# A change to a kernel

A Trainium2 kernel in raw Bass. Each change is traced through the code before it is run; then its result is given, and at the end why.

## The inputs

The reference program's inputs, by name, type and shape:

~~~text
L0_attn_x: float32 [32, 256, 128]
L0_attn_wq: float32 [128, 1024]
L0_attn_wk_down: float32 [128, 64]
L0_attn_wv_down: float32 [128, 64]
L0_attn_wk_up: float32 [32, 128]
L0_attn_wv_up: float32 [32, 128]
L0_attn_wo: float32 [1024, 128]
L0_ffn_switch_w: float32 [128, 8]
L0_ffn_switch_b: float32 [8]
L0_ffn_w1: float32 [8, 128, 512]
L0_ffn_b1: float32 [8, 512]
L0_ffn_w2: float32 [8, 512, 128]
L0_ffn_b2: float32 [8, 128]
L1_attn_w_qkv: float32 [384, 128]
L1_attn_w_out: float32 [128, 128]
L1_attn_b_out: float32 [128]
L1_ffn_w_gate: int32 [384, 128]
L1_ffn_w_up: int32 [384, 128]
L1_ffn_w_down: int32 [128, 384]
L2_attn_ln_gamma: float32 [128]
L2_attn_ln_beta: float32 [128]
L2_attn_W_in: float32 [128, 512]
L2_attn_b_in: float32 [512]
L2_attn_conv_w: float32 [256, 3]
L2_attn_conv_b: float32 [256]
L2_attn_W_delta: float32 [256, 256]
L2_attn_b_delta: float32 [256]
L2_attn_W_out: float32 [256, 128]
L2_attn_b_out: float32 [128]
L2_ffn_W1: float32 [8, 512, 128]
L2_ffn_b1: float32 [8, 512]
L2_ffn_W2: float32 [8, 128, 512]
L2_ffn_b2: float32 [8, 128]
L3_attn_w_in: float32 [256, 128]
L3_attn_b_in: float32 [256]
L3_attn_w_a: float32 [128, 1, 32]
L3_attn_b_a: float32 [128]
L3_attn_w_b: float32 [128, 1, 32]
L3_attn_b_b: float32 [128]
L3_attn_w_out: float32 [128, 256]
L3_attn_b_out: float32 [128]
L3_ffn_wqkv: float32 [2, 128, 1536]
L3_ffn_q_scale: float32 [2, 64]
L3_ffn_k_scale: float32 [2, 64]
L3_ffn_wo: float32 [2, 512, 128]
L3_ffn_ln_g: float32 [2, 128]
L3_ffn_ln_b: float32 [2, 128]
L3_ffn_w1: float32 [2, 128, 682]
L3_ffn_b1: float32 [2, 682]
L3_ffn_w2: float32 [2, 341, 128]
L3_ffn_b2: float32 [2, 128]
~~~

## The kernel

This version passes the check below. Parts that the changes do not touch are left out, as marked.

~~~python
import itertools
from contextlib import ExitStack
import numpy as np
import concourse.bass as bass
from concourse import mybir
F32 = mybir.dt.float32
I32 = mybir.dt.int32
U32 = mybir.dt.uint32
BF16 = mybir.dt.bfloat16
ALU = mybir.AluOpType
ACT = mybir.ActivationFunctionType
AX = mybir.AxisListType
P = 128
B, T = 32, 256
N = B * T
C = 512
# ... lines 17 to 21 left out
HEADS, N_KV, LAT = 8, 2, 32
# ... lines 23 to 28 left out
TAPS3, DEPTH, DH, WINDOW, HID3 = 32, 2, 64, 64, 341
QKV = 3 * HEADS * DH
BLK = 32
class Step:
    def __init__(self, sem, by):
        self.sem, self.by, self.base, self.per = sem, by, by * PRIME, 0
        self.inc = (sem, by)
    def at(self, i, n=0):
        first = self.base + (n + 1) * self.by
        return (self.sem, i * (self.per * self.by) + first)
class Stage:
    def __init__(self, rounds, early=(), **per):
        self.rounds, self.early, self.per = rounds, early, per
    def __enter__(self):
        for name, per in self.per.items():
            STEPS[name].per = per
            STEPS[name].base += (name in self.early) * per * STEPS[name].by
    def __exit__(self, *_):
        for name, per in self.per.items():
            STEPS[name].base += self.rounds * per * STEPS[name].by
            STEPS[name].per = 0
STEPS = {}
NUMBER = []
COMPUTE = [
    "mean", "centered", "squared", "variance", "deviation", "logged", "scaled", "normed", "copied",
    "projected", "freed_act", "freed_dve", "scores", "masked", "rowmax", "exps", "turned", "turned_sb",
    "mixed", "rowsum", "widened", "attended", "table", "sumsq", "rnorm", "straight", "crossed", "rotated", "unit",
    "up", "act_a", "act_b", "gated", "down", "silu", "weighed", "added", "prep", "prep_sb",
# ... lines 57 to 63 stand in the diff
def cols(i, u, width, parts=2):
    return bass.ds(i * (parts * width) + u * width, width)
def build(nc, a, out):
# ... lines 67 to 90 left out
        ps = ctx.enter_context(nc.psum_tensor("banks", [P, 8, C], F32))
# ... lines 92 to 108 left out
def on_chip(nc, mem):
    NUMBER.append(len(NUMBER))
    return lambda name, *shape, dt=F32: mem.enter_context(nc.sbuf_tensor(f"{name}_{NUMBER[-1]}", list(shape), dt))
def bank(ps, n, *shape):
    size = int(np.prod(shape))
    v = ps[:, n, 0:size]
    if len(shape) == 1:
        return v
    names = "abc"[:len(shape)]
    return v.rearrange(f"p ({' '.join(names)}) -> p {' '.join(names)}", **dict(zip(names[1:], shape[1:])))
def start(nc, m, a):
    S = STEPS
    with nc.Block() as block:
# ... lines 122 to 126 left out
        def _(pool):
            pool.memset(m["ident"][:], 0.0).then_inc(S["g1"].sem, 1)
# ... lines 129 to 137 left out
            for qb in range(2):
                pool.affine_select(out=m["causal"][:, qb, :], in_=m["causal"][:, qb, :], compare_op=ALU.is_ge,
                                   fill=NEG, base=qb * P, pattern=[[-1, T]], channel_multiplier=1)
                last = pool.affine_select(out=m["band"][:, qb, :], in_=m["band"][:, qb, :], compare_op=ALU.is_ge,
# ... lines 142 to 150 left out
    S = STEPS
# ... lines 152 to 161 left out
    S = STEPS
    R = ROUNDS
    with ExitStack() as mem:
        gate = on_chip(nc, mem)("gate", P, 2, C)
        with Stage(R, silu=2, weighed=2, added=2), nc.Block() as block:
# ... lines 167 to 172 left out
                        act.wait_ge(S["first"].sem, PRIME)
# ... lines 174 to 184 left out
                        sp.wait_ge(S["first"].sem, PRIME)
# ... lines 186 to 188 left out
    S = STEPS
# ... lines 190 to 194 left out
def layer_norm(nc, ps, m, src, dst, affine=None, shifted=False):
    S, W = STEPS, 4
    R = N // (W * C)
    with ExitStack() as mem:
        buf = on_chip(nc, mem)
        xc, sq, sd = buf("ln_xc", P, W, C), buf("ln_sq", P, W, C), buf("ln_sd", P, W, C)
# ... lines 201 to 208 left out
        with Stage(R, mean=W, centered=W, squared=W, variance=W, logged=W, deviation=W, scaled=W, normed=W,
# ... lines 210 to 213 left out
                    pool.memset(hs[:], 0.0).then_inc(S["first"].sem, 1)
                    pool.wait_ge(S["first"].sem, S["first"].base + 1)
# ... lines 216 to 248 left out
            def _(dve):
                with dve.Fori(0, R) as i:
# ... lines 251 to 257 left out
                    for u in range(W):
# ... lines 259 to 264 left out
                        else:
                            dve.tensor_tensor(dst[:, cols(i, u, C, W)], xc[:, u], sd[:, u], ALU.mult)\
                                .then_inc(*S["normed"].inc)
# ... lines 268 to 274 left out
def shift_in(pool, dst, src, i, u, width, free, parts=2, first=None):
    S = STEPS
    seqs = width // T
    pool.wait_ge(*free)
    pool.wait_ge(S["first"].sem, PRIME)
    for b in range(seqs):
        at = (i * (parts * width) + u * width if first is None else first) + b * T
        pool.tensor_copy(dst[0:64, b, :], src[0:64, bass.ds(at, T)])
        last = pool.tensor_copy(dst[64:128, b, 1:T], src[64:128, bass.ds(at, T - 1)])
    last.then_inc(*S["copied"].inc)
# ... lines 285 to 299 left out
        buf = on_chip(nc, mem)
# ... lines 301 to 327 left out
        latent_attention(nc, ps, m, w, PAIRS // 2, PAIRS // 2, gather, [])
        gate_tokens(nc, ps, m, r, got)
def first_norm(nc, ps, m, a, r, w, rows, sorted_x):
# ... lines 331 to 337 stand in the diff
        load(nc, [(both[:, P:], a["L0_ffn_switch_w"]), (sb[:], a["L0_ffn_switch_b"].partition_broadcast(P))])
        later = [(wqt[:], a["L0_attn_wq"]), (wkut[:], a["L0_attn_wk_up"]), (wvut[:], a["L0_attn_wv_up"]),
                 (wo[:], a["L0_attn_wo"].rearrange("(h d) o -> d h o", d=P)),
                 (wkd[:], a["L0_attn_wk_down"]), (w["wvd"][:], a["L0_attn_wv_down"])]
        def tokens(c):
            return slice(c * C, (c + 1) * C)
        def tile_bank(c, k):
            return 4 + 2 * (c % 2) + k // 2, (k % 2) * (P + EXPERTS)
        with Stage(R, mean=1, centered=1, squared=1, variance=1, logged=1, deviation=1, normed=1, turned=1, turned_sb=1,
# ... lines 347 to 349 left out
                pool.tensor_copy(both[:, 0:P], m["ident"][:])
# ... lines 351 to 356 left out
                for k in range(TILES // 8 + 1):
                    sp.dma_start(tile_rows(sorted_x, 8 * k, 8), zeros[:]).then_inc(S["loaded"].sem, 16)
                sp.wait_ge(S["loaded"].sem, S["loaded"].base + 16 * (len(later) + TILES // 8 + 1))
# ... lines 360 to 414 stand in the diff
                        dve.tensor_copy(rows[:, 4 * n:4 * n + 4].rearrange("p (b k) d -> p b k d", b=2), got[:, :, :, 0:P])\
                            .then_inc(*S["turned_sb"].inc)
# ... lines 417 to 422 stand in the diff
            @block.tensor
            def _(pe):
                for h in range(HEADS):
                    pe.matmul(ps[:, 0, h * LAT:(h + 1) * LAT], wqt[:, h], wkut[:], start=True, stop=True)
                for h in range(HEADS):
# ... lines 428 to 431 left out
            def _(dve):
# ... lines 433 to 441 left out
                dve.tensor_copy(w["wv"][:], bank(ps, 1, 2, P)).then_inc(*S["prep_sb"].inc)
def latent_attention(nc, ps, m, w, first_pair, pairs, move, weights):
    S = STEPS
    W = 3 * P
    with ExitStack() as mem:
        buf = on_chip(nc, mem)
        wq, wk, wv, wvd, hide, one = (w[n] for n in ("wq", "wk", "wv", "wvd", "hide", "one"))
        xf = buf("xf", P, 2, T)
        qt, kt, v = buf("qt", P, 2, 2, T), buf("kt", P, 2, 2, T), buf("v_tok", P, 2, 2, N_KV * LAT)
        pr, nm, pt = buf("probs", P, 2, 2, W), buf("minus_max", P, 2, 2, 2), buf("probs_t", P, 4, 2, W)
# ... lines 452 to 454 left out
        def here(i, n, per):
            return there(i, n, per, pairs)
        def pe_scores(pe, i, j):
            u, c, s = j % 8 // 4, j % 4 // 2, j % 2
            pe.wait_ge(*S["exps"].at(i, j - 2))
            if j % 4 == 0:
                pe.wait_ge(*S["k_sb"].at(i, j // 4))
                pe.wait_ge(*S["q_sb"].at(i, j // 4))
# ... lines 463 to 471 left out
            mm.then_inc(*S["scores"].inc)
        def pe_turn(pe, i, j):
            pe.wait_ge(*S["exps"].at(i, j))
            pe.wait_ge(*S["turned_sb"].at(i, j - 1))
# ... lines 476 to 478 left out
            mm.then_inc(*S["turned"].inc)
        def pe_mix(pe, i, g):
            u, c = g % 4 // 2, g % 2
            pe.wait_ge(*S["turned_sb"].at(i, 2 * g + 1))
            pe.wait_ge(*S["v_sb"].at(i, g // 2))
            if c == 0:
                pe.wait_ge(*S["attended"].at(i, g // 2 - 1))
            for kb in range(2):
                for r in range(4):
                    mm = pe.matmul(ps[32 * r:32 * r + 32, 6, c * T + kb * P:(c + 1) * T], v[:, u, kb, c * LAT:(c + 1) * LAT],
                                   pt[:, (2 * g + r // 2) % 4, r % 2, kb * T:T + kb * P], start=(kb == 0), stop=(kb == 1))
            mm.then_inc(*S["mixed"].inc)
# ... lines 491 to 499 left out
        def pe_project(pe, i, n, w, name):
            for c in range(2):
                mm = pe.matmul(ps[:, 7, c * T:(c + 1) * T], w(c), xf[:, n % 2], start=True, stop=True)
            mm.then_inc(*S[name].inc)
# ... lines 504 to 515 left out
        with Stage(pairs, **names), Stage(1, moved0=TOK), nc.Block() as block:
# ... lines 517 to 563 left out
                            pool.tensor_copy(xf[:, u], m["xn"][:, at:at + T]).then_inc(*S["copied"].inc)
# ... lines 565 to 571 left out
            def _(act):
                act.preload_act_table_set("exp_and_others")
                def exps(i, j):
                    u, c, s = j % 8 // 4, j % 4 // 2, j % 2
                    act.wait_ge(*S["rowmax"].at(i, j))
                    act.wait_ge(*S["turned"].at(i, j - 2))
                    if j % 4 == 0:
                        act.wait_ge(*S["rowsum"].at(i, j // 4 - 2))
                    for e in range(2):
                        head = 4 * c + 2 * s + e
                        for qb in range(2):
                            span = slice(qb * P, P + qb * T)
                            last = act.activation(pr[:, j % 2, e, span], ps[:, 2 * s + e, span], ACT.Exp,
                                                  bias=nm[:, s, qb, e:e + 1], accum_out=sums[:, u, qb, head:head + 1])
                    last.then_inc(*S["exps"].inc)
# ... lines 587 to 608 left out
                                act.wait_ge(S["first"].sem, PRIME)
# ... lines 610 to 613 left out
            def _(dve):
                def rowmax(i, j):
# ... lines 616 to 639 left out
                            dve.tensor_copy(pt[:, (t - 1) % 4], ps[:, 4:6, 0:W]).then_inc(*S["turned_sb"].inc)
# ... lines 641 to 643 left out
                            dve.tensor_copy(kt[:, u], bank(ps, 7, 2, T)).then_inc(*S["k_sb"].inc)
# ... lines 645 to 649 left out
    S = STEPS
    E = EXPERTS
    with ExitStack() as mem:
        buf = on_chip(nc, mem)
# ... lines 654 to 656 left out
        before, ones = buf("before", P, P), buf("ones", P, E * TOK)
# ... lines 658 to 664 left out
        with Stage(1, v1=25, a1=1, m1=1), nc.Block() as block:
# ... lines 666 to 752 left out
    S = STEPS
    R, LAG = TILES // 8, 2
    with ExitStack() as mem:
        buf = on_chip(nc, mem)
# ... lines 757 to 759 left out
        with Stage(R, made, turned=2, copied=2, up=8, gated=8, act_a=8, down=8, added=8, g1=8, g2=8, fetched0=1,
                   fetched1=1, stored0=1, stored1=1), nc.Block() as block:
# ... lines 762 to 768 left out
                        sp.wait_ge(S["first"].sem, PRIME)
                        sp.dma_start(tile_rows(sorted_y, i * 8 + 4 * u, 4), ys[:, u]).then_inc(*S[f"stored{u}"].inc)
                        sp.wait_ge(*S["turned"].at(i, u - 1))
                        sp.wait_ge(S["first"].sem, PRIME)
# ... lines 773 to 816 left out
                        pool.wait_ge(S["first"].sem, PRIME)
# ... lines 818 to 824 left out
                act.wait_ge(S["first"].sem, PRIME)
# ... lines 826 to 866 left out
    S, R = STEPS, ROUNDS * 2
    with ExitStack() as mem:
        gate = on_chip(nc, mem)("gate", P, 2, C)
        with Stage(R, silu=1, turned=1, weighed=1, added=1), nc.Block() as block:
# ... lines 871 to 897 left out
                        dve.tensor_tensor(x, x, gate[:, (c - 1) % 2], ALU.add).then_inc(*S["added"].inc)
def linear_attention(nc, ps, m, a):
    S = STEPS
    with ExitStack() as mem:
        buf = on_chip(nc, mem)
# ... lines 903 to 909 left out
        with Stage(PAIRS, copied=2, projected=2, m1=2, m2=2, m3=2, m4=2, v1=2, v2=2, v3=2, v4=2, v5=2, v6=2, v7=2,
# ... lines 911 to 927 left out
                        pool.wait_ge(S["first"].sem, PRIME)
                        pool.tensor_copy(xf[:, u], m["xn"][:, cols(i, u, T)]).then_inc(*S["copied"].inc)
# ... lines 930 to 977 left out
                        act.wait_ge(S["first"].sem, PRIME)
# ... lines 979 to 981 left out
            def _(dve):
                dve.wait_ge(S["g5"].sem, S["g5"].base + 3)
                with dve.Fori(0, PAIRS) as i:
# ... lines 985 to 987 left out
                        dve.tensor_scalar(ks[:, u], k_ps, 0.0, None, ALU.min).then_inc(*S["v1"].inc)
# ... lines 989 to 992 left out
                    for u in range(2):
                        k_ps = bank(ps, u, 2, 2, P)[:, :, 0]
# ... lines 995 to 1016 left out
def integer_ffn(nc, ps, m, a):
    S, R = STEPS, ROUNDS
    FT = HID1 // P
    with ExitStack() as mem:
        buf = on_chip(nc, mem)
# ... lines 1022 to 1027 left out
        with Stage(R, up=2 * FT, act_a=2 * FT, gated=2 * FT, m1=2 * FT, silu=2, weighed=2, added=2), nc.Block() as block:
# ... lines 1029 to 1075 left out
def scan_mixer(nc, ps, m, a):
    S, R = STEPS, ROUNDS
    IT = INNER // P
    with ExitStack() as mem:
        buf = on_chip(nc, mem)
# ... lines 1081 to 1111 left out
        with Stage(R, FRONT, m4=2, v7=4, v8=4, v9=4, added=2, **{n: 4 for n in FRONT}), nc.Block() as block:
# ... lines 1113 to 1146 left out
            def _(act):
                act.preload_act_table_set("sigmoid_and_others")
                act.wait_ge(S["g5"].sem, S["g5"].base + 1)
                def front(i, k):
                    for q in range(IT):
# ... lines 1152 to 1154 left out
                        act.activation(vp[:, slot(k, q), :, TAPS2 - 1:], bank(ps, q, 2, T), ACT.Identity,
                                       bias=bin_[:, q:q + 1]).then_inc(*S["a1"].inc)
                    for q in range(IT):
# ... lines 1158 to 1160 left out
                        act.activation(gt[:, slot(k, q)], ps[:, 2 + q, :], ACT.Sigmoid,
                                       bias=bin_[:, IT + q:IT + q + 1]).then_inc(*S["a4"].inc)
# ... lines 1163 to 1207 left out
            def dve_scan(dve, i, u, q):
# ... lines 1209 to 1211 left out
                for b in range(2):
# ... lines 1213 to 1216 left out
                    last = dve.tensor_tensor_scan(sc[:, h, 1, back], dl[:, h, back], bb[:, h, back], 0.0,
# ... lines 1218 to 1245 left out
def grouped_ffn(nc, ps, m, a):
    S = STEPS
    R = GROUPS // 2
    IT = INTER // P
    with ExitStack() as mem:
        buf = on_chip(nc, mem)
# ... lines 1252 to 1255 left out
        with Stage(R, fetched0=4, fetched1=4, m1=2, v1=2, m2=4, silu=4, weighed=4, added=4), nc.Block() as block:
# ... lines 1257 to 1268 left out
                            sp.wait_ge(S["first"].sem, PRIME)
# ... lines 1270 to 1305 left out
                        dve.tensor_copy(wc[:, u], ps[:, u, 0:P]).then_inc(*S["v1"].inc)
# ... lines 1307 to 1312 left out
                        dve.tensor_tensor(x, x, gate[:, k % 2], ALU.add).then_inc(*S["added"].inc)
def conv_mixer(nc, ps, m, a):
    S = STEPS
    SEQS, K = 16, T // BLK
    R = B // SEQS
    ZS, OUTS = SEQS, SEQS // 2
    CS = C // (SEQS * K)
    SETS = BLK // CS
    with ExitStack() as mem:
        buf = on_chip(nc, mem)
# ... lines 1323 to 1342 left out
        W = 3 * BLK
# ... lines 1344 to 1352 left out
        with Stage(R, m1=ZS, a1=ZS, v1=ZS, m2=2 * SETS, v2=2 * SETS, a2=SETS, v3=SETS, v4=OUTS, m3=OUTS, a3=OUTS), \
# ... lines 1354 to 1378 left out
            def _(act):
                act.preload_act_table_set("sigmoid_and_others")
                with act.Fori(0, R) as i:
# ... lines 1382 to 1390 left out
                    for k in range(OUTS):
                        act.wait_ge(*S["m3"].at(i, k))
                        act.wait_ge(S["first"].sem, PRIME)
                        act.activation(m["s"][:, bass.ds(i * (SEQS * T) + k * C, C)], ps[:, 6 + k % 2, :],
                                       ACT.Identity, bias=bo[:, 0:1]).then_inc(*S["a3"].inc)
            @block.vector
            def _(dve):
                def add_bias(i, n):
                    dve.wait_ge(*S["m2"].at(i, n))
                    dve.wait_ge(*S["v3"].at(i, n // 2 - 2))
                    dve.tensor_tensor(cc[:, n // 2 % 2, n % 2].rearrange("p (c n) -> p c n", c=CS),
                                      bank(ps, 2 + n % 4, CS, SEQS * K),
                                      bt[:, n % 2, n // 2 * CS:(n // 2 + 1) * CS].unsqueeze(2)
                                      .to_broadcast([P, CS, SEQS * K]), ALU.add).then_inc(*S["v2"].inc)
                def gate(i, g):
                    dve.wait_ge(*S["a2"].at(i, g))
                    for q in range(2):
                        last = dve.tensor_tensor(zt[:, q, g * CS:(g + 1) * CS],
# ... lines 1409 to 1411 left out
                    last.then_inc(*S["v3"].inc)
                with dve.Fori(0, R) as i:
# ... lines 1414 to 1425 left out
                    for k in range(OUTS):
                        dve.wait_ge(*S["m3"].at(i, k - 2))
                        for q in range(2):
                            seqs = zt[:, q, :, 2 * k:2 * k + 2]
# ... lines 1430 to 1436 stand in the diff
    QW = HEADS * DH
    R = TOK // 4
    with ExitStack() as mem:
        buf = on_chip(nc, mem)
# ... lines 1441 to 1448 stand in the diff
        pr, pt = buf("probs", P, 2, HEADS, P), buf("probs_t", P, 2, C)
        nr, nm = buf("minus_raw", P, HEADS), buf("minus_max", P, 2, HEADS)
        sums, rs = buf("row_sums", P, 2, HEADS), buf("inv_sums", P, HEADS)
        o, ot = buf("attended_tok", P, QW), buf("ot", P, 4, P)
# ... lines 1453 to 1455 left out
        def here(i, n, per=4):
            return there(i, n, per, R)
        def by_head(x):
            return x.rearrange("p (h d) -> p h d", d=DH)
        def by_half(x):
            return x.rearrange("p (h a d) -> p h a d", a=2, d=DH // 2)
        def misc(k, j):
            return 6 + (len(MISC) * k + j) % 2
        def pe_free(pe, i, k, j):
# ... lines 1465 to 1473 stand in the diff
            tb, b0 = k % 2, 2 * (k % 2)
            pe.wait_ge(*S["qt_sb"].at(i, k))
            pe.wait_ge(*S["kt_sb"].at(i, k))
            pe.wait_ge(*S["exps"].at(i, 2 * (k - 2) + 1))
            for par in range(2):
                pe.matmul(bank(ps, b0 + par, 4, P), one[:], hide[:, tb:tb + 1].to_broadcast([P, 4, P]),
                          start=True, stop=False)
            keys = kt[:, k // 2].rearrange("p c (w t) -> p c w t", t=WINDOW)
# ... lines 1482 to 1492 left out
            mm.then_inc(*S["scores"].inc)
        def pe_turn(pe, i, k, h):
            pe.wait_ge(*S["exps"].at(i, 2 * k + h))
            pe.wait_ge(*S["turned_sb"].at(i, 2 * k + h - 1))
            for n in range(4):
                mm = pe.transpose(ps[:, 4, n * P:(n + 1) * P], pr[:, k % 2, 4 * h + n], m["ident"][:])
            mm.then_inc(*S["turned"].inc)
        def pe_mix(pe, i, k, h):
            tb = k % 2
            pe.wait_ge(*S["turned_sb"].at(i, 2 * k + h))
            if h == 0:
                pe.wait_ge(*S["attended"].at(i, k - 1))
                pe.wait_ge(*S["v_sb"].at(i, k))
                if tb:
                    pe.wait_ge(*S["v_mixed"].at(i, k // 2))
            for n in range(4):
                at = slice((4 * h + n) * DH, (4 * h + n + 1) * DH)
                for w in range(2):
                    mm = pe.matmul(ps[64 * w:64 * w + 64, 5, at], pt[:, h, n * P + 64 * w:n * P + 64 * w + 64],
                                   vm[:, at] if tb and not w else va[:, k % 4, at], start=True, stop=True)
            mm.then_inc(*S["mixed"].inc)
        def pe_project(pe, i, k, n, j, name):
            pe_free(pe, i, k, j)
            w = "qkv".index(name) * QW
            pe.wait_ge(*S["copied"].at(i, n // 2))
            pe.matmul(ps[:, misc(k, j)], hf[:, n // 2 % 2, 0, n % 2 * P:(n % 2 + 1) * P], wqkv[:, w:w + QW],
                      start=True, stop=True).then_inc(*S[name + "_ps"].inc)
        def pe_turn_qk(pe, i, k, j, name):
            pe_free(pe, i, k, j)
            n = k + 1
# ... lines 1523 to 1532 stand in the diff
            @block.gpsimd
            def _(pool):
                pool.memset(hf[:], 0.0).then_inc(S["g5"].sem, 1)
                pool.wait_ge(S["g5"].sem, S["g5"].base + 2)
                for tb in range(2):
                    for w in range(2):
                        pool.tensor_tensor(tab[:, tb, 2 * w], rope[:, tb, 2 * w], qks[:, w], ALU.mult)
                        last = pool.tensor_tensor(
                            tab[:, tb, 2 * w + 1].rearrange("p (a d) -> p a d", a=2),
                            rope[:, tb, 2 * w + 1].rearrange("p (a d) -> p a d", a=2),
                            qks[:, w].rearrange("p (a d) -> p a d", a=2)[:, ::-1], ALU.mult)
                last.then_inc(S["g5"].sem, 1)
                pool.wait_ge(S["g5"].sem, S["g5"].base + 3)
                def slot(i, k):
# ... lines 1547 to 1561 stand in the diff
                                           ALU.mult).then_inc(*S["unit"].inc)
# ... lines 1563 to 1583 stand in the diff
                def slot(i, k):
                    if here(i, k):
                        pe_scores(pe, i, k)
                    if here(i, k + 1):
                        pe_turn_qk(pe, i, k, QT_AT, "qt")
                    if here(i, k - 3):
                        pe_free(pe, i, k, OUT_AT)
                        pe.wait_ge(*S["ot_sb"].at(i, k - 3))
                        for c in range(4):
                            mm = pe.matmul(ps[:, misc(k, OUT_AT), 0:P], wo[:, c], ot[:, c], start=(c == 0), stop=(c == 3))
                        mm.then_inc(*S["o_ps"].inc)
                    if here(i, k + 3):
                        pe_project(pe, i, k, k + 3, Q_AT, "q")
                    if here(i, k - 1):
# ... lines 1598 to 1610 stand in the diff
                        for c in range(4):
# ... lines 1612 to 1661 stand in the diff
                        act.wait_ge(*S["rowmax"].at(i, k - 2))
# ... lines 1663 to 1678 stand in the diff
                dve.tensor_scalar(qks[:, 0], qks[:, 0], 8.0, None, ALU.mult)
                band = m["band"]
                dve.tensor_scalar(hide[:, 0], band[:, 0, 0:P], -1e30, None, ALU.max)
                dve.tensor_scalar(hide[:, 1, 0:64], band[:, 1, P:P + 64], -1e30, None, ALU.max)
                dve.tensor_scalar(hide[0:64, 1, 64:], band[0:64, 1, 64:P], -1e30, None, ALU.max)
# ... lines 1684 to 1693 stand in the diff
                        dve.reciprocal(rs[:], sums[:, k % 2]).then_inc(*S["rowsum"].inc)
                        dve.wait_ge(*S["rowsum"].at(i, k - 2))
                        dve.wait_ge(*S["mixed"].at(i, 2 * (k - 2) + 1))
                        dve.wait_ge(*S["ot_ps"].at(i, k - 3))
# ... lines 1698 to 1703 stand in the diff
                        dve.wait_ge(*S["rowmax"].at(i, k - 1))
                        dve.tensor_reduce(nr[:].rearrange("p (b c) -> p b c", b=2),
                                          ps[:, 2 * (k % 2):2 * (k % 2) + 2].rearrange("p b (c t) -> p b c t", c=4),
                                          AX.X, ALU.max, negate=True).then_inc(*S["rawmax"].inc)
                        dve.wait_ge(*S["rawmax"].at(i, k))
                        dve.tensor_tensor(nm[:, k % 2].rearrange("p (b c) -> p b c", b=2),
                                          nr[:].rearrange("p (b c) -> p b c", b=2),
                                          rn[:, k % 4, 0:HEADS].rearrange("p (c b) -> p b c", b=2), ALU.mult)\
                            .then_inc(*S["rowmax"].inc)
                    if here(i, k - 3):
                        xn = m["xn"][:, bass.ds((i * 4 + k - 3) * P, P)]
# ... lines 1715 to 1744 stand in the diff
    S, R = STEPS, ROUNDS
    FT = 3
    with ExitStack() as mem:
        buf = on_chip(nc, mem)
# ... lines 1749 to 1752 left out
        with Stage(R, up=2 * FT, act_a=2 * FT, gated=2 * FT, m1=2 * FT, added=2), nc.Block() as block:
            @block.tensor
            def _(pe):
                with pe.Fori(0, R) as i:
                    for u in range(2):
                        for f in range(FT + 1):
# ... lines 1759 to 1765 left out
                            if f >= 1:
                                pe.wait_ge(*S["gated"].at(i, h - 1))
                                if f == 1:
                                    pe.wait_ge(*S["added"].at(i, u - 2))
# ... lines 1770 to 1773 left out
            def _(act):
                act.preload_act_table_set("gelu_and_others")
                with act.Fori(0, R) as i:
                    for h in range(2 * FT):
                        act.wait_ge(*S["up"].at(i, h))
                        act.wait_ge(*S["gated"].at(i, h - 2))
                        act.activation(gg[:, h % 2], ps[:, 2 * (h % 2) + 1, :], ACT.Gelu,
                                       bias=b1[:, 1, h % FT:h % FT + 1]).then_inc(*S["act_a"].inc)
            @block.vector
            def _(dve):
                with dve.Fori(0, R) as i:
                    for u in range(2):
                        for h in range(FT * u, FT * (u + 1)):
                            dve.wait_ge(*S["act_a"].at(i, h))
                            dve.wait_ge(*S["m1"].at(i, h - 2))
                            dve.scalar_tensor_tensor(hd[:, h % 2], ps[:, 2 * (h % 2), :], b1[:, 0, h % FT:h % FT + 1],
                                                     gg[:, h % 2], ALU.add, ALU.mult).then_inc(*S["gated"].inc)
                        xn = m["xn"][:, cols(i, u, C)]
                        dve.wait_ge(*S["m1"].at(i, FT * (u + 1) - 1))
                        dve.scalar_tensor_tensor(xn, ps[:, 4 + u, :], b2[:, 0:1], xn, ALU.add, ALU.add)\
                            .then_inc(*S["added"].inc)
def rope_tables():
# ... lines 1796 to 1799 left out
    scale = base[None, :] ** ((t - T // 2) / float(WINDOW // 2))[:, None]
    freqs, scale = np.concatenate([freqs, freqs], -1), np.concatenate([scale, scale], -1)
# ... lines 1802 to 1839 left out
~~~

## The check

Each version is built for the chip and then run in the instruction-level simulator with its race detector on. The run must end, and the outputs must be finite and agree with the reference within bounds. A version can fail by a data race, a semaphore race, a deadlock, NaN or inf, wrong values, a read of memory that it has not written, or a refusal by the build. The simulator fills memory that was never written with NaN and refuses most reads of bytes that still belong to an earlier tile.

## Change 1, to the kernel above

~~~diff
--- before.py
+++ after.py
@@ -57,7 +57,7 @@
     "m1", "m2", "m3", "m4", "v1", "v2", "v3", "v4", "v5", "v6", "v7", "v8", "v9", "a1", "a2", "a3",
     "a4", "g1", "g2", "g3", "g4", "g5", "t_add", "first",
     "spread", "spread_sb", "q_ps", "q_sb", "k_ps", "k_sb", "v_ps", "v_sb", "o_ps", "o_sb",
-    "v_mixed", "rawmax", "qt_ps", "qt_sb", "kt_ps", "kt_sb", "ot_ps", "ot_sb",
+    "v_mixed", "rawmax", "q_sq", "k_sq", "q_cross", "k_cross", "qt_ps", "qt_sb", "kt_ps", "kt_sb", "ot_ps", "ot_sb",
 ]
 MOVES = ["loaded", "stored", "fetched0", "fetched1", "stored0", "stored1"]
 POOL_MOVES = ["moved0", "moved1"]
@@ -331,7 +331,7 @@
     S, R = STEPS, ROUNDS * 2
     with ExitStack() as mem:
         buf = on_chip(nc, mem)
-        xc, sq, sd = buf("ln_xc", P, 4, C), buf("ln_sq", P, 2, C), buf("ln_sd", P, 2, C)
+        xc, sq, sd = buf("ln_xc", P, 4, C), buf("ln_sq", P, 4, C), buf("ln_sd", P, 2, C)
         both, sb, zeros = buf("ident_switch", P, P + EXPERTS), buf("switch_b", P, EXPERTS), buf("zero_rows", P, 8, P)
         wqt, wkut, wvut, wo = buf("wqt", P, HEADS, P), buf("wkut", P, LAT), buf("wvut", P, LAT), buf("wo0", P, HEADS, P)
         wkd = buf("wkd", P, N_KV * LAT)
@@ -360,55 +360,50 @@
             @block.tensor
             def _(pe):
                 pe.wait_ge(S["g5"].sem, S["g5"].base + 1)
-                for c in range(R + 2):
+                for c in range(R + 4):
                     if c < R:
                         pe.wait_ge(*S["centered"].at(c, -2))
                         pe.matmul(ps[:, c % 2], m["mean"][:], m["x"][:, tokens(c)], start=True, stop=True)\
                             .then_inc(*S["mean"].inc)
-                    if 1 <= c <= R:
-                        pe.wait_ge(*S["squared"].at(c, -1))
-                        pe.wait_ge(*S["logged"].at(c, -3))
-                        pe.matmul(ps[:, 2 + (c - 1) % 2], m["mean"][:], sq[:, (c - 1) % 2], start=True, stop=True)\
+                    if 2 <= c < R + 2:
+                        pe.wait_ge(*S["squared"].at(c, -2))
+                        pe.wait_ge(*S["logged"].at(c, -4))
+                        pe.matmul(ps[:, 2 + c % 2], m["mean"][:], sq[:, (c - 2) % 4], start=True, stop=True)\
                             .then_inc(*S["variance"].inc)
-                    if c >= 2:
-                        pe.wait_ge(*S["normed"].at(c, -2))
-                        pe.wait_ge(*S["v1"].at(c, -4))
+                    if c >= 4:
+                        pe.wait_ge(*S["normed"].at(c, -4))
+                        pe.wait_ge(*S["v1"].at(c, -6))
                         for k in range(4):
                             b, at = tile_bank(c, k)
-                            first = (c - 2) * C + k * P
+                            first = (c - 4) * C + k * P
                             mm = pe.matmul(ps[:, b, at:at + P + EXPERTS], m["xn"][:, first:first + P], both[:],
                                            start=True, stop=True)
                         mm.then_inc(*S["turned"].inc)
             @block.scalar
             def _(act):
                 act.preload_act_table_set("natural_log_exp_and_others")
-                for c in range(R + 1):
+                for c in range(R + 2):
                     if c < R:
                         act.wait_ge(*S["centered"].at(c, 0))
+                        act.wait_ge(*S["variance"].at(c, -4))
+                        act.activation(sq[:, c % 4], xc[:, c % 4], ACT.Square).then_inc(*S["squared"].inc)
+                    if c >= 2:
                         act.wait_ge(*S["variance"].at(c, -2))
-                        act.activation(sq[:, c % 2], xc[:, c % 4], ACT.Square).then_inc(*S["squared"].inc)
-                    if c >= 1:
-                        act.wait_ge(*S["variance"].at(c, -1))
-                        act.wait_ge(*S["normed"].at(c, -3))
-                        act.activation(sd[:, (c - 1) % 2], ps[:, 2 + (c - 1) % 2], ACT.Ln, bias=m["eps"][:, 0:1])\
+                        act.wait_ge(*S["normed"].at(c, -4))
+                        act.activation(sd[:, c % 2], ps[:, 2 + c % 2], ACT.Ln, bias=m["eps"][:, 0:1])\
                             .then_inc(*S["logged"].inc)
-                        act.wait_ge(*S["logged"].at(c, -1))
-                        act.activation(sd[:, (c - 1) % 2], sd[:, (c - 1) % 2], ACT.Exp, scale=-0.5)\
-                            .then_inc(*S["deviation"].inc)
+                        act.wait_ge(*S["logged"].at(c, -2))
+                        act.activation(sd[:, c % 2], sd[:, c % 2], ACT.Exp, scale=-0.5).then_inc(*S["deviation"].inc)
             @block.vector
             def _(dve):
-                for c in range(R + 3):
+                for c in range(R + 5):
                     if c < R:
                         dve.wait_ge(*S["mean"].at(c, 0))
                         dve.wait_ge(*S["normed"].at(c, -4))
                         dve.tensor_tensor(xc[:, c % 4], m["x"][:, tokens(c)], ps[:, c % 2], ALU.subtract)\
                             .then_inc(*S["centered"].inc)
-                    if 1 <= c <= R:
-                        dve.wait_ge(*S["deviation"].at(c, -1))
-                        dve.tensor_tensor(m["xn"][:, tokens(c - 1)], xc[:, (c - 1) % 4], sd[:, (c - 1) % 2], ALU.mult)\
-                            .then_inc(*S["normed"].inc)
-                    if c >= 3:
-                        n = c - 3
+                    if 5 <= c:
+                        n = c - 5
                         b, _ = tile_bank(n, 0)
                         got = ps[:, b:b + 2, 0:2 * (P + EXPERTS)].rearrange("p b (k d) -> p b k d", k=2)
                         dve.wait_ge(*S["turned"].at(n, 0))
@@ -417,6 +412,10 @@
                         dve.tensor_tensor(r["lg"][:, 4 * n:4 * n + 4].rearrange("p (b k) e -> p b k e", b=2), got[:, :, :, P:],
                                           sb[:].unsqueeze(1).unsqueeze(1).to_broadcast([P, 2, 2, EXPERTS]), ALU.add)\
                             .then_inc(*S["v1"].inc)
+                    if 2 <= c < R + 2:
+                        dve.wait_ge(*S["deviation"].at(c, -2))
+                        dve.tensor_tensor(m["xn"][:, tokens(c - 2)], xc[:, (c - 2) % 4], sd[:, c % 2], ALU.mult)\
+                            .then_inc(*S["normed"].inc)
         S["g5"].base += 1
         S["loaded"].base += 16 * (len(later) + TILES // 8 + 1)
         with Stage(1, prep=1, prep_sb=1), nc.Block() as block:
@@ -1430,7 +1429,8 @@
                             last = dve.transpose(ob[:, k % 2, q].rearrange("p (b k t) -> p b k t", b=2, k=K),
                                                  seqs.rearrange("p c b k -> p b k c"))
                         last.then_inc(*S["v4"].inc)
-MISC = [("qt_sb", 1), ("added", -3), ("q_sb", 3), ("kt_sb", 1), ("k_sb", 3), ("v_sb", 1), ("ot_sb", -2)]
+MISC = [(1, ["qt_sb"]), (-3, ["added"]), (3, ["q_sq", "q_cross"]), (1, ["kt_sb"]), (3, ["k_sq", "k_cross"]), (1, ["v_sb"]),
+        (-2, ["ot_sb"])]
 QT_AT, OUT_AT, Q_AT, KT_AT, K_AT, V_AT, OT_AT = range(7)
 def local_attention(nc, ps, m, a, layer):
     S = STEPS
@@ -1441,8 +1441,8 @@
         wqkv, wo = buf("wqkv3", P, QKV), buf("wo3", P, 4, P)
         rope, tab, qks = buf("rope", P, 2, 4, DH), buf("rope_scaled", P, 2, 4, DH), buf("qk_scale", P, 2, DH)
         hide, one = buf("hide", P, 2, P, dt=BF16), buf("ident_bf", P, P, dt=BF16)
-        hf, qk, sq = buf("hf", P, 2, 1, T), buf("qk_raw", P, 2, 2 * QW), buf("qk_sq", P, 2 * QW)
-        st, tw = buf("qk_rot", P, 2, 2 * QW), buf("qk_cross", P, 2, 2 * QW)
+        hf, sq = buf("hf", P, 2, 1, T), buf("qk_sq", P, 2 * QW)
+        st, tw = buf("qk_rot", P, 4, 2 * QW), buf("qk_cross", P, 2, 2 * QW)
         ss, rn = buf("sumsq", P, 16), buf("rnorm", P, 4, 16)
         qt, kt = buf("qt", P, 2, 4, P), buf("kt", P, 2, 4, T)
         va, vm = buf("v_tok", P, 4, QW), buf("v_mixed", P, QW)
@@ -1465,9 +1465,10 @@
             u = len(MISC) * k + j - 2
             while u >= -4 * len(MISC):
                 k, j = divmod(u, len(MISC))
-                name, ahead = MISC[j]
+                ahead, names = MISC[j]
                 if here(i, k + ahead):
-                    pe.wait_ge(*S[name].at(i, k + ahead))
+                    for name in names:
+                        pe.wait_ge(*S[name].at(i, k + ahead))
                     return
                 u -= 2
         def pe_scores(pe, i, k):
@@ -1523,10 +1524,10 @@
             pe.wait_ge(*S["unit"].at(i, n))
             for c in range(4):
                 first = (name == "kt") * QW + c * P
-                mm = pe.transpose(ps[:, misc(k, j), c * P:(c + 1) * P], st[:, n % 2, first:first + P], m["ident"][:])
+                mm = pe.transpose(ps[:, misc(k, j), c * P:(c + 1) * P], st[:, n % 4, first:first + P], m["ident"][:])
             mm.then_inc(*S[name + "_ps"].inc)
-        per = dict.fromkeys(["q_ps", "k_ps", "v_ps", "q_sb", "k_sb", "v_sb", "squared", "straight", "sumsq", "v1", "logged",
-                             "rnorm", "crossed", "rotated", "unit", "qt_ps", "kt_ps", "qt_sb", "kt_sb", "scores",
+        per = dict.fromkeys(["q_ps", "k_ps", "v_ps", "q_sq", "k_sq", "v_sb", "q_cross", "k_cross", "sumsq", "v1", "logged",
+                             "rnorm", "rotated", "unit", "qt_ps", "kt_ps", "qt_sb", "kt_sb", "scores",
                              "rawmax", "rowmax", "rowsum", "attended", "ot_ps", "ot_sb", "o_ps", "added"], 4)
         per.update(copied=2, v_mixed=2, g2=2, exps=8, turned=8, turned_sb=8, mixed=8)
         with Stage(R, **per), nc.Block() as block:
@@ -1547,15 +1548,13 @@
                     if k % 2 and here(i, k):
                         pool.wait_ge(*S["v_sb"].at(i, k))
                         pool.wait_ge(*S["mixed"].at(i, 2 * (k - 2) + 1))
-                        pool.wait_ge(*S["unit"].at(i, k))
-                        if here(i, k + 2):
-                            pool.wait_ge(*S["crossed"].at(i, k + 2))
+                        pool.wait_ge(*S["unit"].at(i, k + 1 if here(i, k + 1) else k))
                         pool.sem_inc(S["g2"].sem, 1)
                         pool.tensor_copy(vm[0:64], va[0:64, k % 4])
                         pool.tensor_copy(vm[64:128], va[64:128, k % 4 - 1]).then_inc(*S["v_mixed"].inc)
                         pool.wait_ge(*S["v_mixed"].at(i, k // 2))
                     if here(i, k + 2):
-                        heads = by_head(st[:, k % 2, QW:])
+                        heads = by_head(st[:, (k + 2) % 4, QW:])
                         pool.wait_ge(*S["rnorm"].at(i, k + 2))
                         pool.wait_ge(*S["rotated"].at(i, k + 2))
                         pool.tensor_tensor(heads, heads, rn[:, (k + 2) % 4, 8:].unsqueeze(2).to_broadcast([P, HEADS, DH]),
@@ -1563,21 +1562,8 @@
                     if k % 2 == 0 and here(i, k + 4):
                         first = (i * 2 + k // 2 + 2) * T
                         pool.wait_ge(*S["unit"].at(i, k + 2))
-                        pool.wait_ge(*S["crossed"].at(i, k + 2))
                         shift_in(pool, hf[:, k // 2], m["xn"], i, 0, T, S["v_ps"].at(i, k + 1), first=first)
                         pool.wait_ge(*S["copied"].at(i, k // 2 + 2))
-                    if here(i, k + 3):
-                        n = (k + 3) % 2
-                        pool.wait_ge(*S["q_sb"].at(i, k + 3))
-                        pool.wait_ge(*S["k_sb"].at(i, k + 3))
-                        pool.wait_ge(*S["rotated"].at(i, k + 1))
-                        for w in range(2):
-                            at = slice(w * QW, (w + 1) * QW)
-                            last = pool.tensor_tensor(
-                                by_half(tw[:, n, at]), by_half(qk[:, n, at])[:, :, ::-1, :],
-                                tab[:, n, 2 * w + 1].rearrange("p (a d) -> p a d", a=2).unsqueeze(1)
-                                .to_broadcast([P, HEADS, 2, DH // 2]), ALU.mult)
-                        last.then_inc(*S["crossed"].inc)
                 rounds_of(pool, R, 1, 0, lambda i: [slot(i, k) for k in range(4)])
             @block.tensor
             def _(pe):
@@ -1598,13 +1584,15 @@
                         pe_turn(pe, i, k - 1, 0)
                     if here(i, k + 1):
                         pe_turn_qk(pe, i, k, KT_AT, "kt")
-                    if here(i, k + 3):
-                        pe_project(pe, i, k, k + 3, K_AT, "k")
                     if here(i, k - 1):
                         pe_mix(pe, i, k - 1, 0)
                         pe_turn(pe, i, k - 1, 1)
+                    if here(i, k + 3):
+                        pe_project(pe, i, k, k + 3, K_AT, "k")
                     if here(i, k + 1):
                         pe_project(pe, i, k, k + 1, V_AT, "v")
+                    if here(i, k - 1):
+                        pe_mix(pe, i, k - 1, 1)
                     if here(i, k - 2):
                         pe_free(pe, i, k, OT_AT)
                         pe.wait_ge(*S["attended"].at(i, k - 2))
@@ -1612,50 +1600,33 @@
                             mm = pe.transpose(ps[:, misc(k, OT_AT), c * P:(c + 1) * P], o[:, c * P:(c + 1) * P],
                                               m["ident"][:])
                         mm.then_inc(*S["ot_ps"].inc)
-                    if here(i, k - 1):
-                        pe_mix(pe, i, k - 1, 1)
                 rounds_of(pe, R, 1, 1, lambda i: [slot(i, k) for k in range(4)])
             @block.scalar
             def _(act):
                 act.preload_act_table_set("natural_log_exp_and_others")
-                def exps(i, k, h):
-                    act.wait_ge(*S["rowmax"].at(i, k))
-                    act.wait_ge(*S["turned"].at(i, 2 * (k - 2) + h))
-                    if h == 0:
-                        act.wait_ge(*S["rowsum"].at(i, k - 2))
-                    for n in range(4):
-                        head = 4 * h + n
+                def exps(i, k, h, pair):
+                    if pair == 0:
+                        act.wait_ge(*S["rowmax"].at(i, k))
+                        act.wait_ge(*S["turned"].at(i, 2 * (k - 2) + h))
+                        if h == 0:
+                            act.wait_ge(*S["rowsum"].at(i, k - 2))
+                    for head in (4 * h + 2 * pair, 4 * h + 2 * pair + 1):
                         c, par = divmod(head, 2)
                         last = act.activation(pr[:, k % 2, head], ps[:, 2 * (k % 2) + par, c * P:(c + 1) * P], ACT.Exp,
                                               scale=rn[:, k % 4, head:head + 1], bias=nm[:, k % 2, 4 * par + c:4 * par + c + 1],
                                               accum_out=sums[:, k % 2, head:head + 1])
-                    last.then_inc(*S["exps"].inc)
+                    if pair == 1:
+                        last.then_inc(*S["exps"].inc)
+                def turned(i, k, h):
+                    act.wait_ge(*S["turned"].at(i, 2 * k + h))
+                    act.wait_ge(*S["mixed"].at(i, 2 * (k - 1) + h))
+                    act.activation(pt[:, h], ps[:, 4], ACT.Copy).then_inc(*S["turned_sb"].inc)
                 def slot(i, k):
-                    if here(i, k + 2):
-                        act.wait_ge(*S["k_sb"].at(i, k + 2))
-                        act.wait_ge(*S["sumsq"].at(i, k + 1))
-                        act.activation(sq[:], qk[:, k % 2], ACT.Square).then_inc(*S["squared"].inc)
                     if here(i, k + 1):
                         act.wait_ge(*S["qt_ps"].at(i, k + 1))
                         act.wait_ge(*S["scores"].at(i, k - 1))
                         act.activation(qt[:, (k + 1) % 2], bank(ps, misc(k, QT_AT), 4, P), ACT.Copy)\
                             .then_inc(*S["qt_sb"].inc)
-                    if here(i, k + 3):
-                        act.wait_ge(*S["q_ps"].at(i, k + 3))
-                        act.wait_ge(*S["squared"].at(i, k + 1))
-                        act.wait_ge(*S["straight"].at(i, k + 1))
-                        act.wait_ge(*S["crossed"].at(i, k + 1))
-                        act.activation(qk[:, (k + 3) % 2, 0:QW], ps[:, misc(k, Q_AT)], ACT.Copy).then_inc(*S["q_sb"].inc)
-                    if here(i, k):
-                        exps(i, k, 0)
-                    if here(i, k + 1):
-                        act.wait_ge(*S["kt_ps"].at(i, k + 1))
-                        act.wait_ge(*S["scores"].at(i, k - 1))
-                        act.activation(kt[:, (k + 1) // 2 % 2, :, (k + 1) % 2 * P:((k + 1) % 2 + 1) * P],
-                                       bank(ps, misc(k, KT_AT), 4, P), ACT.Copy).then_inc(*S["kt_sb"].inc)
-                    if here(i, k + 3):
-                        act.wait_ge(*S["k_ps"].at(i, k + 3))
-                        act.activation(qk[:, (k + 3) % 2, QW:], ps[:, misc(k, K_AT)], ACT.Copy).then_inc(*S["k_sb"].inc)
                     if here(i, k + 2):
                         r = rn[:, (k + 2) % 4]
                         act.wait_ge(*S["v1"].at(i, k + 2))
@@ -1663,16 +1634,38 @@
                         act.activation(r, ss[:], ACT.Ln).then_inc(*S["logged"].inc)
                         act.wait_ge(*S["logged"].at(i, k + 2))
                         act.activation(r, r, ACT.Exp, scale=-0.5).then_inc(*S["rnorm"].inc)
+                    if here(i, k + 3):
+                        act.wait_ge(*S["q_ps"].at(i, k + 3))
+                        act.wait_ge(*S["sumsq"].at(i, k + 2))
+                        act.activation(sq[:, 0:QW], ps[:, misc(k, Q_AT)], ACT.Square).then_inc(*S["q_sq"].inc)
+                    if here(i, k - 1):
+                        turned(i, k - 1, 0)
+                    if here(i, k + 1):
+                        act.wait_ge(*S["kt_ps"].at(i, k + 1))
+                        act.wait_ge(*S["scores"].at(i, k - 1))
+                        act.activation(kt[:, (k + 1) // 2 % 2, :, (k + 1) % 2 * P:((k + 1) % 2 + 1) * P],
+                                       bank(ps, misc(k, KT_AT), 4, P), ACT.Copy).then_inc(*S["kt_sb"].inc)
+                    if here(i, k):
+                        exps(i, k, 0, 0)
+                    if here(i, k - 1):
+                        turned(i, k - 1, 1)
+                    if here(i, k + 3):
+                        act.wait_ge(*S["k_ps"].at(i, k + 3))
+                        act.activation(sq[:, QW:], ps[:, misc(k, K_AT)], ACT.Square).then_inc(*S["k_sq"].inc)
+                    if here(i, k):
+                        exps(i, k, 0, 1)
                     if here(i, k + 1):
                         act.wait_ge(*S["v_ps"].at(i, k + 1))
                         act.wait_ge(*S["mixed"].at(i, 2 * (k - 2) + 1))
                         act.activation(va[:, (k + 1) % 4], ps[:, misc(k, V_AT)], ACT.Copy).then_inc(*S["v_sb"].inc)
+                    if here(i, k):
+                        exps(i, k, 1, 0)
                     if here(i, k - 2):
                         act.wait_ge(*S["ot_ps"].at(i, k - 2))
                         act.wait_ge(*S["o_ps"].at(i, k - 3))
                         act.activation(ot[:], bank(ps, misc(k, OT_AT), 4, P), ACT.Copy).then_inc(*S["ot_sb"].inc)
                     if here(i, k):
-                        exps(i, k, 1)
+                        exps(i, k, 1, 1)
                 rounds_of(act, R, 1, 1, lambda i: [slot(i, k) for k in range(4)])
             @block.vector
             def _(dve):
@@ -1684,10 +1677,15 @@
                 dve.tensor_scalar(hide[64:, 1, 64:], band[64:, 1, P + 64:], -1e30, None, ALU.max)
                 dve.tensor_copy(one[:], m["ident"][:]).then_inc(S["g5"].sem, 1)
                 dve.wait_ge(S["g5"].sem, S["g5"].base + 3)
-                def turned(i, k, h):
-                    dve.wait_ge(*S["turned"].at(i, 2 * k + h))
-                    dve.wait_ge(*S["mixed"].at(i, 2 * (k - 1) + h))
-                    dve.tensor_copy(pt[:, h], ps[:, 4]).then_inc(*S["turned_sb"].inc)
+                def rotate(i, k, w, name, b):
+                    n = (k + 3) % 4
+                    at = slice(w * QW, (w + 1) * QW)
+                    dve.wait_ge(*S[name + "_ps"].at(i, k + 3))
+                    dve.tensor_tensor(by_head(st[:, n, at]), bank(ps, b, HEADS, DH),
+                                      tab[:, n % 2, 2 * w:2 * w + 1].to_broadcast([P, HEADS, DH]), ALU.mult)
+                    dve.tensor_tensor(by_half(tw[:, n % 2, at]), by_half(ps[:, b])[:, :, ::-1, :],
+                                      tab[:, n % 2, 2 * w + 1].rearrange("p (a d) -> p a d", a=2).unsqueeze(1)
+                                      .to_broadcast([P, HEADS, 2, DH // 2]), ALU.mult).then_inc(*S[name + "_cross"].inc)
                 def slot(i, k):
                     if here(i, k - 2):
                         dve.wait_ge(*S["exps"].at(i, 2 * (k - 2) + 1))
@@ -1698,6 +1696,13 @@
                         dve.tensor_tensor(by_head(o[:]), bank(ps, 5, HEADS, DH),
                                           rs[:].unsqueeze(2).to_broadcast([P, HEADS, DH]), ALU.mult)\
                             .then_inc(*S["attended"].inc)
+                    if here(i, k + 2):
+                        dve.wait_ge(*S["q_sq"].at(i, k + 2))
+                        dve.wait_ge(*S["k_sq"].at(i, k + 2))
+                        dve.wait_ge(*S["logged"].at(i, k + 1))
+                        dve.tensor_reduce(ss[:], by_head(sq[:]), AX.X, ALU.add).then_inc(*S["sumsq"].inc)
+                        dve.wait_ge(*S["sumsq"].at(i, k + 2))
+                        dve.tensor_scalar(ss[:], ss[:], 1e-24, None, ALU.max).then_inc(*S["v1"].inc)
                     if here(i, k):
                         dve.wait_ge(*S["scores"].at(i, k))
                         dve.wait_ge(*S["rnorm"].at(i, k))
@@ -1715,30 +1720,15 @@
                         dve.wait_ge(*S["o_ps"].at(i, k - 3))
                         dve.wait_ge(S["first"].sem, PRIME)
                         dve.tensor_tensor(xn, xn, ps[:, misc(k, OUT_AT), 0:P], ALU.add).then_inc(*S["added"].inc)
+                    if here(i, k + 3):
+                        dve.wait_ge(*S["kt_ps"].at(i, k - 1))
+                        rotate(i, k, 0, "q", misc(k, Q_AT))
                     if here(i, k + 2):
-                        dve.wait_ge(*S["squared"].at(i, k + 2))
-                        dve.wait_ge(*S["logged"].at(i, k + 1))
-                        dve.tensor_reduce(ss[:], by_head(sq[:]), AX.X, ALU.add).then_inc(*S["sumsq"].inc)
-                        dve.wait_ge(*S["sumsq"].at(i, k + 2))
-                        dve.tensor_scalar(ss[:], ss[:], 1e-24, None, ALU.max).then_inc(*S["v1"].inc)
-                    if here(i, k - 1):
-                        turned(i, k - 1, 0)
-                    if here(i, k + 2):
-                        dve.wait_ge(*S["straight"].at(i, k + 2))
-                        dve.wait_ge(*S["crossed"].at(i, k + 2))
-                        dve.tensor_tensor(st[:, k % 2], st[:, k % 2], tw[:, k % 2], ALU.add).then_inc(*S["rotated"].inc)
-                    if here(i, k - 1):
-                        turned(i, k - 1, 1)
+                        dve.wait_ge(*S["k_cross"].at(i, k + 2))
+                        dve.tensor_tensor(st[:, (k + 2) % 4], st[:, (k + 2) % 4], tw[:, k % 2], ALU.add)\
+                            .then_inc(*S["rotated"].inc)
                     if here(i, k + 3):
-                        n = (k + 3) % 2
-                        dve.wait_ge(*S["k_sb"].at(i, k + 3))
-                        dve.wait_ge(*S["q_sb"].at(i, k + 3))
-                        dve.wait_ge(*S["kt_ps"].at(i, k + 1))
-                        for w in range(2):
-                            at = slice(w * QW, (w + 1) * QW)
-                            last = dve.tensor_tensor(by_head(st[:, n, at]), by_head(qk[:, n, at]),
-                                                     tab[:, n, 2 * w:2 * w + 1].to_broadcast([P, HEADS, DH]), ALU.mult)
-                        last.then_inc(*S["straight"].inc)
+                        rotate(i, k, 1, "k", misc(k, K_AT))
                 rounds_of(dve, R, 1, 1, lambda i: [slot(i, k) for k in range(4)])
         S["g5"].base += 3
 def gelu_ffn(nc, ps, m, a, layer, h_in):
~~~

### Trace

1. Hunks in order.
- COMPUTE gains `q_sq`, `k_sq`, `q_cross`, `k_cross`.
- `first_norm`: `ln_sq` goes from 2 to 4 slots. Variance trails by 2, turning by 4, draining by 5. `normed` moves after the drain. Banks 0 to 7.
- MISC entries become (ahead, names), and `pe_free` waits on every name.
- `local_attention`: `qk_raw` is gone, `st` goes from 2 to 4 slots, and transposes read `st[:, n % 4]`.
- Pool loses the cross product and the `crossed` waits, and scales `st[:, (k + 2) % 4]`.
- PE issues K after `pe_turn(…, 1)`, and `pe_mix(…, 1)` before OT.
- ACT squares straight from PSUM, takes over `turned`, and splits `exps` into pairs.
- DVE gains `rotate`, which reads banks 6 and 7, and its blocks are reordered.

2. Names and space. The printed COMPUTE list grows from 81 to 85 names; with 8 moves that is 93, under the 256 on the core, of which some are reserved. In `local_attention`, `qk_raw` frees 2*1024*4 = 8192 bytes and `st` adds 8192, so the net is 0. `ln_sq` adds 4096 bytes in `first_norm`; the total there cannot be formed.

3. `first_norm`, first trips. At c=0 and 1 PE fills banks 0 and 1, DVE centers `xc[0]` and `xc[1]`, and ACT squares into `sq[0]` and `sq[1]`. At c=2 PE waits `squared.at(2,-2)` (item 0), reads `sq[0]` and writes bank 2. ACT reads bank 2 into `sd[0]`, and DVE writes `xn` chunk 0 from `xc[0]` and `sd[0]`. The slots agree.

4. Reuse there at c=8. `xc[0]` held item 4, and `normed.at(8,-4)` is item 4, issued by DVE at c=6. `sq[0]` held item 4, covered by `variance.at(8,-4)`. Bank 2 takes item 6 and held item 4, covered by `logged.at(8,-4)`. `sd[0]` is covered by `normed.at(8,-4)`. All four reuses name the right item.

5. Turning. PE at c=4 writes banks 4 and 5 for item 0; DVE at c=5 has n=0 and `tile_bank(0,0)` gives 4. Item 2 at c=6 waits `v1.at(6,-6)`, item 0. Could DVE block itself, with the drain ahead of `normed`? At c it waits turned item c-5, which PE issues at c-1 after `normed` item c-5, done by DVE at c-3, and `squared` item c-3. None needs DVE's later work in trip c. With 16 chunks the last trips are PE c=19 and DVE c=20, n=15. No cycle forms.

6. Tags in `pe_free`. The issue order QT, OUT, Q, KT, K, V, OT still matches the indexes 0 to 6. K waits for Q's bank: `q_sq` and `q_cross` of k+3. OT waits for K's: `k_sq` and `k_cross` of k+3. V waits `kt_sb`. The next QT waits `v_sb`. Each PE overwrite is therefore behind both readers of that bank. Where a user is absent in the last slots, `u -= 2` falls back to the previous user of the same bank.

7. `st` and `tw`. `rotate` at slot k writes `st[(k+3)%4]`, which held tile k-1. `dve.wait_ge(*S["kt_ps"].at(i, k - 1))` covers the KT transposes, the QT ones ahead of them on PE, and Pool's `unit`, which they waited on. `tw[(k+3)%2]` was last read by `rotated` k+1 in slot k-1 on the same engine, and DVE's wait on `sumsq` k+2 in slot k covers that read. The Trainium skill's vector page says the drain does not make a same-engine read-after-write safe, so does the add wait? It has `k_cross.at(i, k + 2)`, whose increment sits on the last of the four writes in DVE order. At tile 0 the slot is -3, and `st[0]`, `tw[0]` and `tab[:, 0]` are used; the later add at k=-2 uses `st[0]` and `tw[0]`. The indexes match.

8. Squares. `q_sq` for k+3 waits `sumsq` k+2, the last reader of `sq`; `k_sq` follows it on ACT. DVE's reduce waits both squares for k+2, then `logged` k+1 before overwriting `ss`. `rn[(k+2)%4]` keeps the wait on `rowmax` k-2; that reaches `scores`, `kt_sb`, `kt_ps` and `unit` of k-2, so Pool's read is over.

9. Removed Pool waits. The `crossed` waits guarded Pool work that no longer exists. For vm, `unit` of k+1 was issued in slot k-1, so it can complete; on the last odd tile it falls back to k. `hf` is refilled after `v_ps` k+1, and K for k+1 was issued two slots earlier, so the moved K projection does not expose it.

10. ACT as owner of `pt`. `turned` waits the transposes and `mixed` of the preceding tile and the same half. PE reuses bank 4 after `turned_sb`. `exps` increments only on pair 1, while pair 0 of the same half takes the waits for `pr` and `rowmax`, and pair 0 of half 0 the one for `sums`; pair 1 is later on ACT.

11. Deadlock, middle slot k. PE: scores k, QT, OUT, Q, turn(k-1,0), KT, mix(k-1,0), turn(k-1,1), K, V, mix(k-1,1), OT. ACT: qt, rnorm, q_sq, turned 0, kt, exps(k,0), turned 1, k_sq, and so on. DVE: attended k-2, sumsq k+2, rowmax k, added k-3, rotate q, rotated, rotate k. `k_sq` needs K; K needs `q_cross`; that needs `rowmax` k, reached through scores k and `k_sq` k+2 of the previous slot. mix(k-1,0) needs `attended` k-2, which waits `ot_ps` k-3 and mix(k-2,1), both in PE slot k-1. OT k-2 needs `k_cross` k+3, after K. Every edge points backward, so the slot drains.

12. Operands. `by_half(ps[:, b])` is [P, 8, 2, 32] with one axis reversed; `tab` is SBUF, so each DVE operation has one PSUM input, within the vector limits. ACT writes fp32 to SBUF. Pool no longer reads the moved data and never touches PSUM.

13. Are both readers of a projection bank ordered? ACT's `Square` and DVE's two products each wait for `q_ps` or `k_ps` of k+3 and read the same bank. Nothing separates them: DVE's reduce of k+2 precedes both and orders neither against the other. The Trainium skill's PSUM page says ScalarE and VectorE reads of one bank and quadrant collide on silicon, reads against reads included. They change no bytes, so a detector of conflicting writes has nothing to report. Whether this simulator reports overlapping reads is not shown by any printed line. This stays open.

14. Weighing. No write is found unordered, no cycle forms, and every new slot index names its tile. The riskiest access is the dual read of banks 6 and 7. Against PE's next write it is closed by `for name in names: pe.wait_ge(...)`. Between the two readers it is unclosed, and a bank-conflict report is the main way this forecast could fail. The unseen space total in `first_norm` is a smaller risk. The version is expected to pass.

Verdict before the run: it passes the check (chance of passing: 75 in 100).

### Result

The version failed with a data race.

~~~text
PsumBankConflict: PSUM bank conflict (core 0): Activation READ(banks) and the earlier DVE READ(banks) both use PSUM bank 7, partitions 0-31, and nothing orders them: the earlier instruction is DVE instruction #1839 and engine Activation is only synchronized with DVE instructions through #1837.
Prior Instruction I-10492 : DVE TensorTensor out=[dt.float32@qk_cross_19_set:[[2048, 128], [1, 512]]] in=[dt.float32@banks_set+3616:[[4096, 128], [64, 8], [-32, 2], [1, 32]], dt.float32@rope_scaled_19_set+64:[[512, 128], [0, 8], [1, 64]]] op=AluOpType.mult  update:S[q_cross]++1
Current Instruction I-9879 : ACT Activation wait:S[sumsq]>=64 out=[dt.float32@qk_sq_19_set:[[1024, 128], [1, 512]]] in=[dt.float32@banks_set+3584:[[4096, 128], [1, 512]], 0, 1, 0] func=ActivationFunctionType.Square  update:S[q_sq]++1
~~~

## Trying a fix

Step 13 found it. Bank 7 (offset 3584 = 7 * 512) is read by ACT's `Square` for `q_sq` and by `rotate`'s `q_cross` product (3616), DVE #1839; Activation is synchronized only through #1837. K has the same slip. `rotate` must wait for the square.

~~~diff
--- before.py
+++ after.py
@@ -1682,4 +1682,5 @@
                     at = slice(w * QW, (w + 1) * QW)
                     dve.wait_ge(*S[name + "_ps"].at(i, k + 3))
+                    dve.wait_ge(*S[name + "_sq"].at(i, k + 3))
                     dve.tensor_tensor(by_head(st[:, n, at]), bank(ps, b, HEADS, DH),
                                       tab[:, n % 2, 2 * w:2 * w + 1].to_broadcast([P, HEADS, DH]), ALU.mult)
~~~

Both calls of `rotate` now start behind ACT's read of their bank, and `pe_free` still keeps PE behind both. The new risk is a cycle. Before `k_sq` of k+3, ACT needs `rowmax` k, `attended` k-2 through PE's mix, and `q_cross` k+3 through K; DVE issues all three before `rotate` for K. `q_sq` needs only `sumsq` k+2 and earlier work. No space or semaphore is added. A hidden second fault is the remaining risk. Chance of passing: 88 in 100.

The patched version failed with a data race.

~~~text
RaceCondition: Single-core race (core 0)
WRITE(inv_sums_19) without proper synchronization with prior op READ(inv_sums_19) which is DVE instruction #2600, but this WRITE is only synchronized with DVE instructions through #2599.
Prior Instruction I-10970 : DVE TensorTensor wait:S[ot_ps]>=126 out=[dt.float32@attended_tok_19_set:[[512, 128], [1, 512]]] in=[dt.float32@banks_set+2560:[[4096, 128], [1, 512]], dt.float32@inv_sums_19_set:[[8, 128], [1, 8], [0, 64]]] op=AluOpType.mult  update:S[attended]++1
Current Instruction I-10975 : DVE Reciprocal wait:S[exps]>=320 out=[dt.float32@inv_sums_19_set:[[8, 128], [1, 8]]] in=[dt.float32@row_sums_19_set+8:[[16, 128], [1, 8]]]  update:S[rowsum]++1
~~~

### A second try, on top of the first

The bank conflict is gone, and a race that it hid now shows. `ot_ps` >= 126 on the prior instruction belongs to `attended` of tile 62, DVE #2600; `exps` >= 320 on the current one fits tile 63. The `reciprocal` of tile 63 overwrites `rs` in the next slot, and DVE is synchronized only through #2599. In middle slots, later waits such as `rawmax` cover the read. Past the last scores tile those blocks vanish. The kernel's DVE `turned(i, 63, 1)` waited for PE transposes issued after a mix that waits `attended` of tile 62; change 1 moved that call to ACT. The repair needs a wait for `attended` of k-3 before `reciprocal`, where the overwrite happens; at k=2 it asks only for the base count.

~~~diff
--- before.py
+++ after.py
@@ -1691,4 +1691,5 @@
                     if here(i, k - 2):
                         dve.wait_ge(*S["exps"].at(i, 2 * (k - 2) + 1))
+                        dve.wait_ge(*S["attended"].at(i, k - 3))
                         dve.reciprocal(rs[:], sums[:, k % 2]).then_inc(*S["rowsum"].inc)
                         dve.wait_ge(*S["rowsum"].at(i, k - 2))
~~~

The wait names DVE's own increment from the previous slot, so it orders the read of `rs` before its overwrite and can close no cycle. Other buffers reused on DVE look covered: `nr` by `rowmax`, `tw` by the `sumsq` wait, `st` by `kt_ps`. The first run got past nearly the whole of this attention layer. What remains is a fault later in the drain, or wrong values, since outputs have not been compared yet. Chance of passing: 88 in 100.

The patched version passed the check.

The first run's conflict is gone under the first try's wait, and the last run confirms both waits together; no chip ran it. It orders both reported pairs and keeps the change. DVE's products give up their overlap with the square. The kept `name + "_ps"` wait is redundant. The first forecast's "`q_sq` needs only `sumsq` k+2 and earlier work" is false: ACT issues `rnorm` k+2 first, which needs the later `v1` k+2, still before `rotate`. The second forecast's "The first run got past nearly the whole of this attention layer" is true only of the run with the first patch: the run of change 1 stopped in the same layer at DVE #1839, 761 DVE instructions before #2600.

## Why change 1 failed

The deciding rule is in the Trainium skill's PSUM page: ScalarE and VectorE must not access one bank and quadrant together, reads included. Before the change ACT alone read the Q and K projections from PSUM, and DVE used the copy in `qk`. That page gives error 1004 and mostly wrong data for overlapping readers. A chip would be harmed whenever they overlap, which the shared release makes likely (not run).

The second rule: the check wants a read ordered before its overwrite even on one engine. No run shows whether a chip would meet that race.

The trace in hindsight. Step 13 went wrong. It found the exact pair and stated the chip rule, then reasoned "They change no bytes, so a detector of conflicting writes has nothing to report" and left the place open. That the detector looks only for writes was assumed, while the cited rule includes reads against reads. Step 14 therefore set a certain missing order below a guess about the tool.

The trace also never examines the reuse of `rs`. Step 10 follows `turned` to ACT but asks only what it needs there, not which DVE order left with its waits, and step 11 looks at a middle slot, where other waits still cover the read. The second run showed the loss in the last slots, so step 14's "No write is found unordered" rests on a search that left `rs` out.

Step 6 holds but answers only whether PE's overwrite follows both readers. The passing kernel never posed the other question, since DVE worked from the SBUF copy after `q_sb` and `k_sb`. The counts in step 2 and the slots in steps 3 to 5 hold.

To carry over. When a change removes an SBUF copy and lets ScalarE and VectorE both read the matmul result from PSUM, look for a wait that orders the two readers against each other, besides the waits that protect the bank from the next matmul. When it moves work to another engine, check in the last slots too which order left with the moved waits.
